# A change to a kernel

A Trainium2 kernel in raw Bass. Each change is traced through the code before it is run; then its result is given, and at the end why.

## The inputs

The reference program's inputs, by name, type and shape:

~~~text
x: float32 [4, 512, 128]
cond_1024: float32 [4, 128]
ctx_768: float32 [4, 77, 96]
L0_xcond_ln1_w: float32 [128]
L0_xcond_ln1_b: float32 [128]
L0_xcond_g1_w: float32 [128, 128]
L0_xcond_g1_b: float32 [128]
L0_xcond_b1_w: float32 [128, 128]
L0_xcond_b1_b: float32 [128]
L0_xcond_ln2_w: float32 [128]
L0_xcond_ln2_b: float32 [128]
L0_xcond_g2_w: float32 [128, 128]
L0_xcond_g2_b: float32 [128]
L0_xcond_b2_w: float32 [128, 128]
L0_xcond_b2_b: float32 [128]
L0_xcond_sa_wq: float32 [128, 1024]
L0_xcond_sa_wkv: float32 [128, 2048]
L0_xcond_sa_wo: float32 [1024, 128]
L0_xcond_sa_bo: float32 [128]
L0_xcond_ca_lnc_w: float32 [96]
L0_xcond_ca_lnc_b: float32 [96]
L0_xcond_ca_wq: float32 [128, 1024]
L0_xcond_ca_wkv: float32 [96, 2048]
L0_xcond_ca_wo: float32 [1024, 128]
L0_xcond_ca_bo: float32 [128]
L0_xcond_ff_w1: float32 [128, 512]
L0_xcond_ff_b1: float32 [512]
L0_xcond_ff_w2: float32 [512, 128]
L0_xcond_ff_b2: float32 [128]
L1_xcond_adaln_w: float32 [1152, 128]
L1_xcond_adaln_b: float32 [1152]
L1_xcond_qn_w: float32 [8]
L1_xcond_qn_b: float32 [8]
L1_xcond_kn_w: float32 [8]
L1_xcond_kn_b: float32 [8]
L1_xcond_ca_in_w: float32 [384, 128]
L1_xcond_ca_in_b: float32 [384]
L1_xcond_ca_out_w: float32 [128, 128]
L1_xcond_ca_out_b: float32 [128]
L1_xcond_cond_w: float32 [128, 96]
L1_xcond_cond_b: float32 [128]
L1_xcond_w1: float32 [512, 128]
L1_xcond_w3: float32 [512, 128]
L1_xcond_w2: float32 [128, 512]
L2_xcond_n1_w: float32 [128, 256]
L2_xcond_n1_b: float32 [256]
L2_xcond_n2_w: float32 [128, 256]
L2_xcond_n2_b: float32 [256]
L2_xcond_n3_w: float32 [128, 256]
L2_xcond_n3_b: float32 [256]
L2_xcond_q1: float32 [128, 1024]
L2_xcond_k1: float32 [128, 1024]
L2_xcond_v1: float32 [128, 1024]
L2_xcond_o1_w: float32 [1024, 128]
L2_xcond_o1_b: float32 [128]
L2_xcond_q2: float32 [128, 1024]
L2_xcond_k2: float32 [96, 1024]
L2_xcond_v2: float32 [96, 1024]
L2_xcond_o2_w: float32 [1024, 128]
L2_xcond_o2_b: float32 [128]
L2_xcond_ff_w1: float32 [128, 1024]
L2_xcond_ff_b1: float32 [1024]
L2_xcond_ff_w2: float32 [512, 128]
L2_xcond_ff_b2: float32 [128]
L3_xcond_W_ada: float32 [128, 768]
L3_xcond_b_ada: float32 [768]
L3_xcond_W_qkv: float32 [128, 384]
L3_xcond_b_qkv: float32 [384]
L3_xcond_W_proj: float32 [128, 128]
L3_xcond_b_proj: float32 [128]
L3_xcond_W_ctx: float32 [96, 128]
L3_xcond_b_ctx: float32 [128]
L3_xcond_W_q: float32 [128, 128]
L3_xcond_W_k: float32 [128, 128]
L3_xcond_W_v: float32 [128, 128]
L3_xcond_W_out: float32 [128, 128]
L3_xcond_b_out: float32 [128]
L3_xcond_W_fc1: float32 [128, 512]
L3_xcond_b_fc1: float32 [512]
L3_xcond_W_fc2: float32 [512, 128]
L3_xcond_b_fc2: float32 [128]
~~~

## The kernel

This version passes the check below. Parts that the changes do not touch are left out, as marked.

~~~python
from contextlib import ExitStack
import concourse.bass as bass
import concourse.mybir as mybir
import numpy as np
F32 = mybir.dt.float32
BF16 = mybir.dt.bfloat16
ACT = mybir.ActivationFunctionType
ALU = mybir.AluOpType
AXIS_X = mybir.AxisListType.X
P = 128
B, N, D = 4, 512, 128
NC, DC = 77, 96
H = 16
QT = N // P
FF = 4 * D
FC = FF // P
SLOTS = 2
EXP_LN_SET = 6
MOD_SCALES = ["L0g1", "L0g2", "L1sc_sa", "L1sc_ca", "L1sc_ff", "L2s1", "L2s2", "L2s3",
              "L3sc_msa", "L3sc_x", "L3sc_mlp"]
MOD_REST = ["L0b1", "L0b2", "L1sh_sa", "L1sh_ca", "L1sh_ff", "L2t1", "L2t2", "L2t3",
            "L3sh_msa", "L3sh_x", "L3sh_mlp", "L1ga_sa", "L1ga_ca", "L1ga_ff"]
MOD_DERIVED = ["L0A1", "L0B1", "L0A2", "L0B2", "L1gb_ca"]
MODS = MOD_SCALES + MOD_REST + MOD_DERIVED
NM = len(MOD_SCALES) + len(MOD_REST)
MOD = {n: i for i, n in enumerate(MODS)}
LN_MODS = {(0, 0): ("L0A1", "L0B1"), (0, 1): ("L0A1", "L0B1"), (0, 2): ("L0A2", "L0B2"),
           (1, 0): ("L1sc_sa", "L1sh_sa"), (1, 1): ("L1sc_ca", "L1sh_ca"), (1, 2): ("L1sc_ff", "L1sh_ff"),
           (2, 0): ("L2s1", "L2t1"), (2, 1): ("L2s2", "L2t2"), (2, 2): ("L2s3", "L2t3"),
           (3, 0): ("L3sc_msa", "L3sh_msa"), (3, 1): ("L3sc_x", "L3sh_x"), (3, 2): ("L3sc_mlp", "L3sh_mlp")}
LN_EPS = ["eps5", "eps6", "eps5", "eps6"]
VECS = (["eps5", "eps6", "lw1", "lb1", "lw2", "lb2", "cw", "cb", "L1cond_b", "L3b_ctx", "L1bo_ca",
# ... lines 33 to 37 left out
VEC = {n: i for i, n in enumerate(VECS)}
KEPT = [("avg", P), ("avg8", P), ("dsel", P), ("ones", 64), ("rope_c", N), ("rope_s", N),
# ... lines 40 to 47 left out
def offsets(pieces):
    at, out = 0, {}
    for name, n in pieces:
        out[name] = (at, n)
        at += n
    return out, at
KEPT_AT, KEPT_N = offsets(KEPT)
FIRST_N = KEPT_AT["L0ff1"][0]
WIDE_AT, WIDE_N = offsets(WIDE0)
WIDE2_N = 4 * 1024
class Attention:
    def __init__(self, layer, cross):
        self.layer, self.cross = layer, cross
        self.wide = layer in (0, 2)
        self.dh = 64 if self.wide else 8
        self.rope = layer == 0
        self.heads = 2 if self.wide else 4
        self.groups = H // self.heads
        self.keys = NC if cross else N
        self.tiles = [NC] if cross else [P] * QT
        self.scale = float(self.dh) ** -0.5
        self.name = f"L{layer}{'c' if cross else 's'}"
        self.vcols = H * (64 if self.wide else 32)
ATTENTIONS = [Attention(layer, cross) for layer in range(4) for cross in (False, True)]
class Group:
    def __init__(self, n, a, s, g):
        self.n, self.a, self.s, self.g = n, a, s, g
        self.region = self.half = self.small = self.before = self.start = self.fresh = self.first_user = None
    def q_tile(self, ring, j, low):
        if not self.a.wide:
            i = 4 * self.half
        elif self.a.cross:
            i = 4 * self.half + 2 * j + low
        else:
            i = 4 * j + low
        return ring[:, self.region, i, :]
    def k_tile(self, ring, small, j, low):
        if self.a.cross:
            if self.a.wide:
                return small[:, self.small, 2 * j + low, :]
            return ring[:, self.region, 4 * self.half + 1, j * NC:(j + 1) * NC]
        return ring[:, self.region, 4 * j + 2 + low if self.a.wide else 1 + j, :]
def make_groups():
    groups, region, half, start = [], 0, 0, 0
# ... lines 92 to 110 left out
class Step:
    def __init__(self, kind, a=None, s=None, G=None, j=None, t=None, c=None, ln=None, head_norm=False, layer=None,
                 part=None):
        self.kind, self.layer, self.G, self.j, self.t, self.c = kind, layer, G, j, t, c
        self.a, self.s = (G.a, G.s) if G is not None else (a, s)
        self.ln, self.head_norm, self.part = ln, head_norm, part
def dense_before(a, s):
    steps = [Step("mean", s=s, ln=(a.layer, int(a.cross))), Step("var", s=s, ln=(a.layer, int(a.cross)))]
    if a.layer == 1 and not a.cross:
        steps += [Step("mean", s=s, ln=(1, "qk"), head_norm=True), Step("var", s=s, ln=(1, "qk"), head_norm=True)]
    return steps + [Step("v", s=s, a=a, t=t, c=c) for t in range(len(a.tiles)) for c in range(a.vcols // 512)]
def feed_forward(layer, s):
    return ([Step("mean", s=s, ln=(layer, 2)), Step("var", s=s, ln=(layer, 2))]
            + [Step("up", s=s, layer=layer, c=c) for c in range(FC)] + [Step("down", s=s, layer=layer)])
def make_plan():
    groups = make_groups()
    ends = {G.n: G.start + G.a.heads * len(G.a.tiles) for G in groups}
    timed = []
    def put(time, order, step):
        timed.append((time, order, len(timed), step))
    project_at = {}
    for G in groups:
# ... lines 133 to 135 left out
        at = first - 5
# ... lines 137 to 144 left out
            for t in range(nmax):
                put(k, 1, Step("max", G=G, j=j, t=t))
                k += 1
            put(k - 1, 2, Step("shift", G=G, j=j))
        put(min(k, max(G.start - 1, k - 1)), 3, Step("rows", G=G))
        k = G.start
        for t in range(len(a.tiles)):
            for j in range(a.heads):
                put(k, 0 if G.n or k else 3.5, Step("scores", G=G, j=j, t=t))
                if j % 2:
                    put(k + 2, 2.5, Step("values", G=G, j=j - 1, t=t))
                k += 1
        put(k + 1 if a.wide else k + 2, 2.7, Step("norm", G=G))
        put(k + 3, 3, Step("out", G=G))
    for n, a in enumerate(ATTENTIONS):
        for s in range(SLOTS):
            steps = dense_before(a, s)
            own = [G for G in groups if G.a is a and G.s == s]
            if n:
                last = [G for G in groups if G.a is ATTENTIONS[n - 1] and G.s == s][-1]
                begin = ends[last.n] + 4
                if not a.cross:
                    steps = feed_forward(a.layer - 1, s) + steps
            elif s == 0:
                begin = -1000
            else:
                begin = 0
            end = project_at[own[0].n]
            spread(put, steps, begin, end)
    for s in range(SLOTS):
        last = [G for G in groups if G.a is ATTENTIONS[-1] and G.s == s][-1]
        spread(put, feed_forward(3, s), ends[last.n] + 4, ends[last.n] + 20)
    timed.sort(key=lambda x: x[:3])
    return in_order([st for _, _, _, st in timed])
def spread(put, steps, begin, end):
    ups = [n for n, st in enumerate(steps) if st.kind == "up"]
    span = max(end - begin, 1)
    for n, st in enumerate(steps):
        place = ups[0] if n in ups else n
        put(begin + int(span * place / len(steps)), 5, st)
def in_order(steps):
    done, out, waiting = set(), [], []
    def needs(st):
        if st.kind in ("mean", "project", "v"):
            a, s = st.a, st.s
            if st.kind == "project":
                return [("v", s, a.name)]
            if st.kind == "mean" and not st.head_norm:
                layer, stage = st.ln
                if stage == 0:
                    return [("down", layer - 1, s)] if layer else []
                return [("outs", s, f"L{layer}{'sc'[stage - 1]}")]
        if st.kind == "max":
            return [("project", st.G.n)]
        if st.kind == "shift":
            return [("max", st.G.n, st.j)]
        if st.kind == "rows":
            return [("shifts", st.G.n)]
        if st.kind == "scores":
            return [("rows", st.G.n)]
        if st.kind == "values":
            return [("scores", st.G.n, st.j + 1, st.t), ("v", st.s, st.a.name)]
        if st.kind == "norm":
            return [("values", st.G.n)]
        if st.kind == "out":
            return [("norm", st.G.n)]
        return []
    def gives(st):
        if st.kind == "v" and st.t == len(st.a.tiles) - 1 and st.c == st.a.vcols // 512 - 1:
            return ("v", st.s, st.a.name)
        if st.kind == "down":
            return ("down", st.layer, st.s)
        if st.kind == "out" and st.G.g == st.a.groups - 1:
            return ("outs", st.s, st.a.name)
        if st.kind == "project" and st.part == "k":
            return ("project", st.G.n)
        if st.kind == "max" and st.t == (0 if st.a.cross else QT - 1):
            return ("max", st.G.n, st.j)
        if st.kind == "shift" and st.j == st.a.heads - 1:
            return ("shifts", st.G.n)
        if st.kind == "rows":
            return ("rows", st.G.n)
        if st.kind == "scores":
            return ("scores", st.G.n, st.j, st.t)
        if st.kind == "values" and st.t == len(st.a.tiles) - 1 and st.j == st.a.heads - 2:
            return ("values", st.G.n)
        if st.kind == "norm":
            return ("norm", st.G.n)
        return None
    def lane(st):
        if st.kind in ("mean", "var", "up", "down", "v"):
            return "dense"
        return st.kind
    for st in steps:
        waiting.append(st)
        again = True
        while again:
            again, blocked, left = False, set(), []
            for x in waiting:
                if lane(x) in blocked or any(n not in done for n in needs(x)):
                    blocked.add(lane(x))
                    left.append(x)
                else:
                    out.append(x)
                    if gives(x) is not None:
                        done.add(gives(x))
                    again = True
            waiting = left
    assert not waiting
    return out
def number(plan):
    at, bank, kinds = {}, 0, {}
    for st in plan:
        a, G, kind = st.a, st.G, st.kind
        st.bank = bank
        if kind == "var":
            st.n = kinds["mean"] - 1
            at["ln", st.s, st.ln] = st.n
        else:
            st.n = kinds.get(kind, 0)
            kinds[kind] = st.n + 1
        if kind in ("mean", "var", "v", "rows", "out", "down"):
            bank += 1
        if kind == "up":
            bank += 2 if st.layer in (1, 2) else 1
        if kind == "project":
            bank += 2 if a.rope else 1
            st.clears = a.wide and st.part == "q"
            st.sets = G.fresh and st.part == "k"
            if st.clears or st.sets:
                kinds["prepared"] = kinds.get("prepared", 0) + 1
            st.prepared = kinds.get("prepared", 0)
            if a.rope:
                st.rope = kinds["rope"] = kinds.get("rope", -1) + 1
            at["project", G.n, st.part] = st
        if kind == "v":
            at["v", st.s, a.name] = st.bank
        if kind == "up":
            at["up"] = bank - 1
        if kind == "down":
            st.up = at["up"]
        if kind == "rows":
            at["rows", G.n] = st.bank
        if kind == "shift":
            at["shift", G.n, st.j] = st.n
            at["shift_n", st.n] = G
        if kind == "max":
            at["max", G.n, st.j] = st.n
        if kind == "scores":
            at["scores", G.n, st.j, st.t] = st.n
            at["scores_end", G.n] = st.n + 1
        if kind == "values":
            at["values", G.n] = st.n
        if kind == "norm":
            at["norm", G.n] = st.n
            at["norm_n", st.n] = st
            if not a.wide:
                st.narrow = kinds["narrow"] = kinds.get("narrow", -1) + 1
        assert kind != "scores" or st.n < 4 or kinds["values"] >= st.n // 2 - 1
        assert kind != "shift" or st.n < 8 or ("rows", at["shift_n", st.n - 8].n) in at
        if kind in ("mean", "out", "down"):
            st.x = at.get(("x", st.s))
        if kind in ("out", "down"):
            at["x", st.s] = st.bank
            if kind == "out":
                at["out", G.n] = st.bank
            else:
                at["down", st.layer, st.s] = st.bank
    return at
def build(nc, x_in, ctx_in, cond_in, vec_in, ident_in, mod_w_in, mod_b_in, cond_w_in, kept_in,
          self0_in, cross0_in, self2_in, cross2_in, out):
    plan = make_plan()
    at = number(plan)
    with ExitStack() as ctx:
        def sb(name, shape, dt=F32):
            return ctx.enter_context(nc.sbuf_tensor(name, shape, dt))
        def sem(name):
            return ctx.enter_context(nc.semaphore(name))
# ... lines 323 to 338 left out
        probs = sb("probs", [P, 4, N])
        heads_out, recip, unnormed = sb("heads_out", [P, 2, N]), sb("recip", [P, N]), sb("unnormed", [P, N])
        rope_a, rope_b = unnormed, sb("rope_b", [P, N])
        hidden = sb("hidden", [P, FC, N])
        general = [ctx.enter_context(nc.psum_tensor(f"general{i}", [P, N], F32)) for i in range(2)]
        max_bank = [ctx.enter_context(nc.psum_tensor(f"max_bank{i}", [P, N], F32)) for i in range(2)]
        score_bank = [ctx.enter_context(nc.psum_tensor(f"score_bank{i}", [P, N], F32)) for i in range(2)]
        value_bank = ctx.enter_context(nc.psum_tensor("value_bank", [P, N], F32))
        denom_bank = ctx.enter_context(nc.psum_tensor("denom_bank", [P, N], F32))
        def w(name, lo=0, n=None):
            first, width = KEPT_AT[name]
            return kept[:, first + lo:first + lo + (width if n is None else n)]
        def wide(a, name, lo, n):
            first = WIDE_AT[name][0] + lo
            return (wide_cross if a.cross else wide_self)[:, first:first + n]
        def v_col(name):
            return vec[:, VEC[name]:VEC[name] + 1]
        def mod(name, s):
            return cur[:, MOD[name], s:s + 1]
        def load_exp_ln():
            nc.scalar.add_instruction(mybir.InstLoadActFuncSet(
                act_func_set_id=EXP_LN_SET, name=nc.get_next_instruction_name(),
                engine=mybir.EngineType.Activation))
# ... lines 362 to 369 left out
        with nc.Block() as block:
# ... lines 371 to 387 left out
            @block.gpsimd
            def _(pool):
                nc.gpsimd.memset(shift_parts[:], 0.0).then_inc(setup_pool, 1)
                nc.gpsimd.memset(recip[:], 1.0 / DC).then_inc(setup_pool, 1)
                pool.wait_ge(setup_pool, 2)
                nc.gpsimd.memset(small[64:128, :, :, :], 0.0).then_inc(setup_pool, 1)
                pool.wait_ge(setup_pool, 3)
                nc.gpsimd.memset(small[64:66, :, 1, :], 1.0).then_inc(setup_pool, 1)
                nc.gpsimd.memset(small[96:98, :, 3, :], 1.0).then_inc(setup_pool, 1)
                pool.wait_ge(setup_pool, 5)
# ... lines 398 to 433 left out
            def _(act):
# ... lines 435 to 437 left out
                act.wait_ge(setup_vector, 12)
                nc.scalar.activation(hidden[:, 1, 0:NK4], hidden[:, 0, 0:NK4], ACT.Square).then_inc(setup_scalar, 1)
                act.wait_ge(setup_tensor, 3)
                nc.scalar.activation(hidden[:, 2, 0:NK4], general[1][:, 0:NK4], ACT.Ln,
                                     bias=v_col("eps5")).then_inc(setup_scalar, 1)
                act.wait_ge(setup_scalar, 3)
                nc.scalar.activation(hidden[:, 3, 0:NK4], hidden[:, 2, 0:NK4], ACT.Exp, scale=-0.5)\
                    .then_inc(setup_scalar, 1)
                act.wait_ge(setup_tensor, 4)
                nc.scalar.activation(ctx_all[:, 2, :], max_bank[0][:, 0:NK4], ACT.Identity,
                                     bias=v_col("L1cond_b")).then_inc(setup_scalar, 1)
                nc.scalar.activation(ctx_all[:, 3, :], max_bank[1][:, 0:NK4], ACT.Identity,
                                     bias=v_col("L3b_ctx")).then_inc(setup_scalar, 1)
                act.wait_ge(setup_scalar, 6)
            @block.tensor
            def _(pe):
# ... lines 454 to 461 left out
                nc.tensor.matmul(general[1][:, 0:NK4], recip[:, 0:P], ctx_all[:, 0, :], start=True,
                                 stop=True).then_inc(setup_tensor, 1)
                pe.wait_ge(setup_scalar, 2)
                nc.tensor.matmul(general[1][:, 0:NK4], recip[0:DC, 0:P], hidden[0:DC, 1, 0:NK4], start=True,
                                 stop=True).then_inc(setup_tensor, 1)
                for i in range(2):
                    last = nc.tensor.matmul(max_bank[i][:, 0:NK4], cond_w[:, i * P:(i + 1) * P],
# ... lines 469 to 478 left out
        values_done, hi_ready, split_done = sems["values_done"], sems["hi_ready"], sems["split_done"]
        rope_sum, operands_set = sems["rope_sum"], sems["operands_set"]
        unnormed_ready, denom_filled = sems["unnormed_ready"], sems["denom_filled"]
        recip_ready, heads_ready, squares_ready = sems["recip_ready"], sems["heads_ready"], sems["squares_ready"]
# ... lines 483 to 487 left out
        def bank_at(i):
            return general[i % 2]
        def wait_bank_free(eng, i):
            if i >= 2:
                eng.wait_ge(bank_done[i % 2], i // 2)
        def wait_bank_done(eng, i):
            eng.wait_ge(bank_done[i % 2], i // 2 + 1)
        def wait_x(eng, st):
            if st.x is None:
                eng.wait_ge(x_loaded, 16 * SLOTS)
            else:
                wait_bank_done(eng, st.x)
        def source(a, s, w_):
            if w_ == "k" and a.cross:
                kind = {0: 0, 2: 1, 1: 2, 3: 3}[a.layer]
                return ctx_cur[:, kind, s * NC:(s + 1) * NC]
            if a.layer == 1 and not a.cross:
                return vs[:, s, 0 if w_ == "q" else 1, 512:1024]
            return hs[:, s, :]
        def wait_source(eng, a, s):
            eng.wait_ge(h_ready, at["ln", s, (a.layer, int(a.cross))] + 1)
            if a.layer == 1 and not a.cross:
                eng.wait_ge(h_ready, at["ln", s, (1, "qk")] + 1)
        def wait_weights(eng, a):
            if a.wide:
                eng.wait_ge({"L0s": self0_loaded, "L0c": cross0_loaded, "L2s": self2_loaded,
                             "L2c": cross2_loaded}[a.name], 16)
        def wait_ring_free(eng, G):
            if G.before is not None:
                eng.wait_ge(scores_filled, at["scores_end", G.before.n])
        def has_bias(a):
            return a.name in ("L1c", "L3s")
        def last_out(n):
            return max(at["out", G.n] for G in (st.G for st in plan if st.kind == "out") if G.a is ATTENTIONS[n])
        def wait_output_banks_free(pe, a, n):
            if n:
                old = at["norm_n", n - 1]
                if old.a.wide or a.wide:
                    pe.wait_ge(heads_ready, n)
                else:
                    pe.wait_ge(unnormed_ready, old.narrow + 1)
        def up_weights(st):
            if st.layer == 1:
                return [w("L1w1", st.c * P, P), w("L1w3", st.c * P, P)]
            if st.layer == 2:
                return [w("L2ff1", FF + st.c * P, P), w("L2ff1", st.c * P, P)]
            return [w(f"L{st.layer}ff1", st.c * P, P)]
        with nc.Fori(0, B // SLOTS) as pair:
            with nc.Block() as block:
                @block.sync
                def _(sp):
                    for s in range(SLOTS):
                        sp.dma_start(xs[:, s, :], x_in[:, bass.ds((pair * SLOTS + s) * N, N)]).then_inc(x_loaded, 16)
# ... lines 541 to 546 left out
                    for s in range(SLOTS):
                        wait_bank_done(sp, at["down", 3, s])
                        sp.dma_start(out[:, bass.ds((pair * SLOTS + s) * N, N)], xs[:, s, :]).then_inc(stored, 16)
                    sp.wait_ge(stored, 16 * SLOTS)
                    sp.wait_ge(reloaded, 2 * 16)
                @block.tensor
                def _(pe):
                    pe.wait_ge(slots_ready, 2)
                    for st in plan:
                        a = st.a
                        i = st.bank
                        if st.kind == "mean":
# ... lines 559 to 564 left out
                            nc.tensor.matmul(bank_at(i)[:], w("avg8" if st.head_norm else "avg"), src,
                                             start=True, stop=True).then_inc(bank_filled, 1)
                        elif st.kind == "var":
                            pe.wait_ge(squares_ready, st.n + 1)
                            wait_bank_free(pe, i)
                            nc.tensor.matmul(bank_at(i)[:], w("avg8" if st.head_norm else "avg"), squared[:],
                                             start=True, stop=True).then_inc(bank_filled, 1)
                        elif st.kind == "v":
                            pe.wait_ge(h_ready, at["ln", st.s, (a.layer, int(a.cross))] + 1)
                            wait_weights(pe, a)
                            wait_bank_free(pe, i)
# ... lines 576 to 599 left out
                        elif st.kind == "max":
                            G, j = st.G, st.j
                            if j == 0 and st.t == 0:
                                keys = at["project", G.n, "k"]
                                pe.wait_ge(split_done, keys.n + 1)
                                if keys.prepared:
                                    pe.wait_ge(operands_set, keys.prepared)
                            if st.n >= 2:
                                pe.wait_ge(max_reduced, st.n - 1)
# ... lines 609 to 618 left out
                        elif st.kind == "rows":
                            pe.wait_ge(shift_split, at["shift", st.G.n, a.heads - 1] + 1)
                            wait_bank_free(pe, i)
                            for j in range(a.heads):
# ... lines 623 to 628 left out
                        elif st.kind == "scores":
                            G, j = st.G, st.j
                            if st.t == 0 and j == 0:
                                wait_bank_done(pe, at["rows", G.n])
                            if st.n >= 2:
                                pe.wait_ge(probs_ready, st.n - 1)
# ... lines 635 to 641 left out
                        elif st.kind == "values":
                            n, nk = at["scores", st.G.n, st.j, st.t], a.tiles[st.t]
                            first, last_tile = st.t == 0, st.t == len(a.tiles) - 1
                            if first and st.j == 0:
                                if st.G.g == 0:
                                    wait_bank_done(pe, at["v", st.s, a.name])
                                wait_output_banks_free(pe, a, at["norm", st.G.n])
                            pe.wait_ge(probs_ready, n + 2)
                            pair_of = [(j, a.heads * st.G.g + j, probs[0:nk, (n + j - st.j) % 4, :])
                                       for j in (st.j, st.j + 1)]
                            width = 64 if a.wide else 32
                            for j, h, prob in pair_of:
                                last = nc.tensor.matmul(value_bank[width * j:width * (j + 1), :],
                                                        vs[0:nk, st.s, st.t, h * width:(h + 1) * width], prob,
                                                        start=first, stop=last_tile)
                            if a.wide:
                                for j, h, prob in pair_of:
                                    last = nc.tensor.matmul(denom_bank[64 * j:64 * j + 64, :], w("ones")[0:nk, :],
                                                            prob, start=first, stop=last_tile)
                            last.then_inc(values_done, 1)
                        elif st.kind == "norm" and not a.wide:
                            pe.wait_ge(unnormed_ready, st.narrow + 1)
                            if st.n >= 1:
                                pe.wait_ge(recip_ready, st.n)
                            nc.tensor.matmul(denom_bank[:], w("dsel"), unnormed[:], start=True, stop=True)\
                                .then_inc(denom_filled, 1)
                        elif st.kind == "out":
                            norm = at["norm", st.G.n]
                            pe.wait_ge(heads_ready, norm + 1)
                            wait_bank_free(pe, i)
                            g = st.G.g
                            left = wide(a, "wo", g * P, P) if a.wide else w(a.name + "_wo", g * P, P)
                            nc.tensor.matmul(bank_at(i)[:], left, heads_out[:, norm % 2, :],
                                             start=True, stop=True).then_inc(bank_filled, 1)
                        elif st.kind == "up":
                            pe.wait_ge(h_ready, at["ln", st.s, (st.layer, 2)] + 1)
# ... lines 678 to 683 left out
                        elif st.kind == "down":
                            wait_bank_free(pe, i)
                            wait_bank_done(pe, st.up)
                            name = {0: "L0ff2", 1: "L1w2", 2: "L2ff2", 3: "L3ff2"}[st.layer]
                            for c in range(FC):
# ... lines 689 to 692 left out
                def _(act):
                    chain = [0]
                    def link(ins):
                        chain[0] += 1
                        ins.then_inc(scalar_chain, 1)
                        act.wait_ge(scalar_chain, chain[0])
                    load_exp_ln()
                    act.wait_ge(slots_ready, 2)
                    for st in plan:
                        a = st.a
                        i = st.bank
                        if st.kind == "mean":
                            wait_bank_done(act, i)
                            if st.n >= 1:
                                act.wait_ge(normed_ready, st.n)
                            nc.scalar.activation(squared[:], centred[:], ACT.Square).then_inc(squares_ready, 1)
                        elif st.kind == "var":
                            act.wait_ge(bank_filled, i + 1)
                            if st.n >= 1:
                                act.wait_ge(normed_ready, st.n)
                            eps = "eps6" if st.head_norm else LN_EPS[st.ln[0]]
                            nc.scalar.activation(rstd[:], bank_at(i)[:], ACT.Ln, bias=v_col(eps))\
                                .then_inc(bank_done[i % 2], 1)
                            wait_bank_done(act, i)
                            nc.scalar.activation(rstd[:], rstd[:], ACT.Exp, scale=-0.5).then_inc(rstd_ready, 1)
                            act.wait_ge(normed_ready, st.n + 1)
                            if st.head_norm:
                                nc.scalar.activation(vs[:, st.s, 0, 512:1024], centred[:], ACT.Identity,
# ... lines 721 to 728 left out
                        elif st.kind == "v" and a.wide:
                            act.wait_ge(bank_filled, i + 1)
                            n = a.tiles[st.t]
                            nc.scalar.activation(vs[0:n, st.s, st.t, st.c * 512:(st.c + 1) * 512],
                                                 bank_at(i)[0:n, :], ACT.Identity).then_inc(bank_done[i % 2], 1)
                        elif st.kind == "project":
                            n, part = (a.keys if st.part == "k" else N), st.part
                            hi = his[:, st.n % 2, 0:n]
                            if st.n >= 2:
                                act.wait_ge(split_done, st.n - 1)
                            if a.rope:
                                act.wait_ge(rope_sum, st.rope + 1)
                                nc.scalar.activation(hi, rope_a[:, 0:n], ACT.Identity).then_inc(hi_ready, 1)
                                continue
                            act.wait_ge(bank_filled, i + 1)
                            if a.wide:
                                nc.scalar.activation(hi, bank_at(i)[:, 0:n], ACT.Identity).then_inc(hi_ready, 1)
                            else:
                                bias = v_col(f"{a.name}_b{part}m_{st.G.g}") if has_bias(a) else 0.0
                                nc.scalar.activation(hi, bank_at(i)[:, 0:n], ACT.Identity,
                                                     scale=v_col(part + "mask"), bias=bias).then_inc(hi_ready, 1)
                        elif st.kind == "rows" and a.wide:
                            act.wait_ge(bank_filled, i + 1)
                            for j in range(2):
                                last = nc.scalar.activation(st.G.q_tile(ring, j, 1)[64:128, :],
                                                            bank_at(i)[64:128, :], ACT.Identity)
                            last.then_inc(bank_done[i % 2], 1)
                        elif st.kind == "scores":
                            nk = a.tiles[st.t]
                            act.wait_ge(scores_filled, st.n + 1)
                            if st.n >= 4:
                                act.wait_ge(values_done, st.n // 2 - 1)
                            nc.scalar.activation(probs[0:nk, st.n % 4, :], score_bank[st.n % 2][0:nk, :], ACT.Exp,
                                                 scale=a.scale).then_inc(probs_ready, 1)
                        elif st.kind == "norm":
                            if st.n >= 1:
                                act.wait_ge(heads_ready, st.n)
                            act.wait_ge(values_done, at["values", st.G.n] + 1)
                            if not a.wide:
                                nc.scalar.activation(unnormed[:], value_bank[:], ACT.Identity)\
                                    .then_inc(unnormed_ready, 1)
                                act.wait_ge(denom_filled, st.narrow + 1)
                            link(nc.scalar.activation(recip[:], denom_bank[:], ACT.Ln))
                            nc.scalar.activation(recip[:], recip[:], ACT.Exp, scale=-1.0).then_inc(recip_ready, 1)
                        elif st.kind == "up":
                            func = {0: ACT.Gelu, 1: ACT.Silu, 2: ACT.Gelu, 3: ACT.Gelu_apprx_tanh}[st.layer]
                            bias = {0: f"L0ff_b1_{st.c}", 2: f"L2ff_g_{st.c}", 3: f"L3ff_b1_{st.c}"}
                            act.wait_ge(bank_filled, i + 1)
                            nc.scalar.activation(hidden[:, st.c, :], bank_at(i)[:], func,
                                                 bias=v_col(bias[st.layer]) if st.layer in bias else 0.0)\
                                .then_inc(bank_done[i % 2], 1)
                            if st.c == FC - 1:
                                load_exp_ln()
                @block.vector
                def _(dve):
                    chain = [0]
                    def link(ins):
                        chain[0] += 1
                        ins.then_inc(vector_chain, 1)
                        dve.wait_ge(vector_chain, chain[0])
# ... lines 789 to 792 left out
                    for st in plan:
# ... lines 794 to 806 left out
                        elif st.kind == "v" and not a.wide:
# ... lines 808 to 810 left out
                            nc.vector.tensor_tensor(vs[0:n, st.s, st.t, 0:512], bank_at(i)[0:n, :], bias[0:n, :],
                                                    ALU.add).then_inc(bank_done[i % 2], 1)
                        elif st.kind == "project":
                            G, part = st.G, st.part
# ... lines 815 to 817 left out
                            if a.rope:
                                if st.n >= 1:
                                    dve.wait_ge(split_done, st.n)
                                    dve.wait_ge(hi_ready, st.n)
                                    dve.wait_ge(rope_sum, st.rope)
                                for k, (product, table) in enumerate(((rope_a, "rope_c"), (rope_b, "rope_s"))):
                                    dve.wait_ge(bank_filled, i + k + 1)
# ... lines 825 to 856 left out
                            elif part == "k":
                                if st.sets:
                                    dve.wait_ge(operands_set, st.prepared)
                                for j in range(4):
                                    rows = slice(32 * j, 32 * j + 32)
# ... lines 862 to 924 left out
                def _(pool):
                    chain = [0]
                    def link(ins):
                        chain[0] += 1
                        ins.then_inc(pool_chain, 1)
                        pool.wait_ge(pool_chain, chain[0])
                    for st in plan:
# ... lines 932 to 934 left out
                        G = st.G
# ... lines 936 to 966 left out
                def _(pool):
                    for s in sems.values():
                        pool.sem_clear(s)
def rows128(m):
    return np.concatenate([m, np.zeros((P - m.shape[0], m.shape[1]), m.dtype)]) if m.shape[0] < P else m
def chunks(m):
    return m.reshape(-1, P, m.shape[1]).transpose(1, 0, 2).reshape(P, -1)
def head_blocks(m, copies):
    out = np.zeros((m.shape[0], H, 32), m.dtype)
    for c in copies:
        out[:, :, c:c + 8] = m.reshape(-1, H, 8)
    return out.reshape(m.shape[0], H * 32)
STACK = (8, 16, 24)
LOW_OF_Q, LOW_OF_K = 24, 16
def swap_pairs(m):
    return m.reshape(m.shape[0], -1, 2)[:, :, ::-1].reshape(m.shape)
def out_rows(m):
    out = np.zeros((4, 4, 32, P), m.dtype)
    out[:, :, 0:8, :] = m.reshape(4, 4, 8, P)
    return out.reshape(4, P, P).transpose(1, 0, 2).reshape(P, 4 * P)
def bias_groups(b, copies, ones=False):
    m = head_blocks(b.reshape(1, P), copies).reshape(4, P)
    if ones:
        m = m.copy()
        m.reshape(4, 4, 32)[:, :, 0:2] = 1.0
    return m
def kernel(**inputs):
    import concourse.bacc as bacc
    from concourse.bass_utils import run_bass_kernel_spmd
    I = {n: np.asarray(v) for n, v in inputs.items()}
# ... lines 997 to 1022 left out
    for n in ("qn_w", "qn_b", "kn_w", "kn_b"):
        vec[n] = np.tile(L1[n], H)
# ... lines 1025 to 1033 left out
        for i, part in enumerate("qk"):
# ... lines 1035 to 1040 left out
    def v_bias(b):
        m = head_blocks(b.reshape(1, P), (0,)).copy()
        m.reshape(H, 32)[:, 8] = 1.0
        return np.repeat(m, P, 0)
# ... lines 1045 to 1051 left out
    rope_c = np.tile(np.repeat(np.cos(ang).T, 2, 0), (2, 1)).astype(f32)
    sign = np.tile(np.array([-1.0, 1.0], f32), P // 2)[:, None]
    rope_s = (np.tile(np.repeat(np.sin(ang).T, 2, 0), (2, 1)) * sign).astype(f32)
# ... lines 1055 to 1073 left out
    def wide_weights(q, k, v, o, swapped):
        parts = [rows128(q), rows128(k), rows128(v), chunks(o)]
        if swapped:
            parts += [rows128(swap_pairs(q)), rows128(swap_pairs(k))]
        return np.concatenate(parts, 1)
# ... lines 1079 to 1092 left out
    args = [nc.dram_tensor(n, a.shape, mybir.dt.from_np(a.dtype), kind="ExternalInput").ap()
            for n, a in arrays.items()]
    out = nc.dram_tensor("out", (P, B * N), F32, kind="ExternalOutput").ap()
# ... lines 1096 to 1099 left out
~~~

## The check

Each version is built for the chip and then run in the instruction-level simulator with its race detector on. The run must end, and the outputs must be finite and agree with the reference within bounds. A version can fail by a data race, a semaphore race, a deadlock, NaN or inf, wrong values, a read of memory that it has not written, or a refusal by the build. The simulator fills memory that was never written with NaN and refuses most reads of bytes that still belong to an earlier tile. The race detector takes semaphore waits and drains, with what follows from them, as order. Queue order serves between TensorE's matmuls and transposes, except in the row-tile case below; on another engine it does not order a compute instruction's write after an earlier compute instruction's read, whatever the distance. It also counts as data races, when nothing orders them, two engines on one PSUM bank and 32-partition quadrant, reads included; two matmuls from different row tiles of one tiling mode into one bank and quadrant; and two Pool instructions in which different Q7 cores both read or both write the same 16 partitions, the cores being counted from each operand's start partition. A wait on an engine's compute instruction covers its earlier compute instructions. Most reads of SBUF or PSUM bytes last written under another tensor's name are refused, padding included.

## Change 1, to the kernel above

~~~diff
--- before.py
+++ after.py
@@ -16,6 +16,9 @@
 FC = FF // P
 SLOTS = 2
 EXP_LN_SET = 6
+GENERAL = 2
+PRICE, AHEAD, IDLE_WEIGHT = 20.0, 60, 0.3
+MODEL = [0]
 MOD_SCALES = ["L0g1", "L0g2", "L1sc_sa", "L1sc_ca", "L1sc_ff", "L2s1", "L2s2", "L2s3",
               "L3sc_msa", "L3sc_x", "L3sc_mlp"]
 MOD_REST = ["L0b1", "L0b2", "L1sh_sa", "L1sh_ca", "L1sh_ff", "L2t1", "L2t2", "L2t3",
@@ -154,6 +157,8 @@
                 if j % 2:
                     put(k + 2, 2.5, Step("values", G=G, j=j - 1, t=t))
                 k += 1
+        if not a.wide:
+            put(k + 1, 2.6, Step("copy", G=G))
         put(k + 1 if a.wide else k + 2, 2.7, Step("norm", G=G))
         put(k + 3, 3, Step("out", G=G))
     for n, a in enumerate(ATTENTIONS):
@@ -175,82 +180,229 @@
         last = [G for G in groups if G.a is ATTENTIONS[-1] and G.s == s][-1]
         spread(put, feed_forward(3, s), ends[last.n] + 4, ends[last.n] + 20)
     timed.sort(key=lambda x: x[:3])
-    return in_order([st for _, _, _, st in timed])
+    return in_order([(time, st) for time, _, _, st in timed])
 def spread(put, steps, begin, end):
     ups = [n for n, st in enumerate(steps) if st.kind == "up"]
     span = max(end - begin, 1)
     for n, st in enumerate(steps):
         place = ups[0] if n in ups else n
         put(begin + int(span * place / len(steps)), 5, st)
+def lane(st):
+    return "dense" if st.kind in ("mean", "var", "up", "down", "v") else st.kind
+SIGNAL = 130
+FP32_512, TILE64, TILE32, BF16_512 = 860, 455, 235, 216
+VECTOR, SCALAR, REDUCE, COPY = 600, 480, 600, 200
+class Clock:
+    def __init__(self):
+        self.free = dict(pe=0.0, act=0.0, dve=0.0, pool=0.0)
+        self.when = {}
+        self.banks = 0
+        self.heads = 0
+        self.count = {}
+    def get(self, *keys):
+        return max([self.when.get(k, 0.0) for k in keys] + [0.0])
+    def try_step(self, st):
+        free, new, idle = dict(self.free), {}, [0.0]
+        now = self.free["pe"]
+        banks = [self.banks]
+        a, G, kind, s = st.a, st.G, st.kind, st.s
+        def use(engine, ready, ns):
+            start = max(free[engine], ready)
+            loss = max(0.0, start - max(free[engine], now))
+            idle[0] += loss if engine == "pe" else IDLE_WEIGHT * loss
+            free[engine] = start + ns
+            return start + ns + SIGNAL
+        def get(*keys):
+            return max([new[k] if k in new else self.when.get(k, 0.0) for k in keys] + [0.0])
+        def product(ready, ns):
+            i = banks[0]
+            banks[0] += 1
+            return use("pe", max(ready, get(("bank", i - GENERAL))), ns), ("bank", i)
+        def part(ns, n):
+            return 50 + (ns - 50) * n / N
+        if kind == "mean":
+            f, b = product(get(("x", s)) if not st.head_norm else get(("h", s)), FP32_512)
+            new[b] = use("dve", max(f, get("h_last")), VECTOR)
+            new["squares"] = use("act", new[b], SCALAR)
+        elif kind == "var":
+            f, b = product(get("squares"), FP32_512)
+            new[b] = use("act", f, SCALAR + 80)
+            r = use("act", new[b], SCALAR)
+            r = use("dve", r, VECTOR)
+            new["h", s] = new["h_last"] = use("act", r, (1 + st.head_norm) * (SCALAR + 220))
+        elif kind == "v":
+            f, b = product(0 if a.cross else get(("h", s)), FP32_512)
+            new[b] = new["v", s] = use("act", f, SCALAR) if a.wide else use("dve", f, VECTOR)
+        elif kind == "project":
+            n = a.keys if st.part == "k" else N
+            ready = 0 if a.cross and st.part == "k" else get(("h", s))
+            filled = [product(ready, part(FP32_512, n)) for _ in range(1 + a.rope)]
+            if a.wide and st.part == "q" or G.fresh and st.part == "k":
+                new["prepared"] = use("pool", 0, 2 * 462)
+            if a.rope:
+                for f, b in filled:
+                    new[b] = use("dve", f, part(490, n))
+                r = use("pool", get(filled[0][1], filled[1][1]), part(1225, n))
+                r = use("act", r, part(430, n))
+                r = use("dve", r, part(490, n))
+            else:
+                f, b = filled[0]
+                r = use("act", f, part(SCALAR, n))
+                r = new[b] = use("dve", r, part(490, n))
+            new["split", G.n] = use("dve", r, 6 * part(COPY, n) if a.wide else 4 * part(COPY, n) * (st.part == "k"))
+        elif kind == "max":
+            n = self.count.get("max", 0)
+            if a.cross:
+                ns = QT * (1 + a.wide) * 35
+            else:
+                ns = (1 + a.wide) * BF16_512
+            f = use("pe", get(("split", G.n), "prepared", ("max", n - 2)), ns)
+            new["max", n] = new["maxed", G.n, st.j] = use("dve", f, part(REDUCE, QT * NC if a.cross else N))
+        elif kind == "shift":
+            r = use("dve", get(("maxed", G.n, st.j)), 72)
+            new["shift", G.n] = use("dve", r, 72)
+        elif kind == "rows":
+            f, b = product(get(("shift", G.n)), 25 * QT * a.heads)
+            new[b] = new["rows", G.n] = use("act", f, 2 * SCALAR) if a.wide else use("dve", f, VECTOR)
+        elif kind == "scores":
+            n = self.count.get("scores", 0)
+            f = use("pe", get(("rows", G.n), ("probs", n - 2)), (1 + a.wide) * BF16_512)
+            new["probs", n] = use("act", max(f, get(("values", n // 2 - 2))), SCALAR)
+        elif kind == "values":
+            n = self.count.get("values", 0)
+            f = get(("probs", 2 * n + 1), ("v", s))
+            if st.t == 0 and st.j == 0:
+                f = max(f, get("output_free"))
+            new["values", n] = new["values_last"] = use("pe", f, 4 * TILE64 if a.wide else 2 * TILE32)
+        elif kind == "copy":
+            new["output_free"] = new["unnormed"] = use("act", get("values_last", "heads_last"), SCALAR)
+        elif kind == "norm":
+            if a.wide:
+                f = get("values_last", "heads_last")
+            else:
+                f = use("pe", get("unnormed"), FP32_512)
+            f = use("act", f, SCALAR)
+            f = use("act", f, SCALAR)
+            new["heads", G.n] = new["heads_last"] = use("dve", f, VECTOR)
+            if a.wide:
+                new["output_free"] = new["heads_last"]
+        elif kind == "out":
+            f, b = product(get(("heads", G.n)), FP32_512)
+            new[b] = new["x", s] = use("dve", f, VECTOR)
+        elif kind == "up":
+            f, b = product(get(("h", s)), FP32_512)
+            new[b] = new["hidden"] = use("act", f, SCALAR + 100 + 1200 * (st.c in (0, FC - 1)))
+            if st.layer in (1, 2):
+                f, b = product(get(("h", s)), FP32_512)
+                new[b] = new["hidden"] = use("dve", f, VECTOR)
+        elif kind == "down":
+            f, b = product(get("hidden"), 4 * FP32_512)
+            new[b] = new["x", s] = use("dve", f, VECTOR)
+        return idle[0], free, new, banks[0]
+    def take(self, st, tried):
+        _, self.free, new, self.banks = tried
+        self.when.update(new)
+        self.count[st.kind] = self.count.get(st.kind, 0) + 1
 def in_order(steps):
-    done, out, waiting = set(), [], []
+    done, clock = set(), Clock()
+    lanes = {}
+    for time, st in steps:
+        lanes.setdefault(lane(st), []).append((time, st))
+    lanes = {k: v[::-1] for k, v in lanes.items()}
+    counts = {}
     def needs(st):
-        if st.kind in ("mean", "project", "v"):
-            a, s = st.a, st.s
-            if st.kind == "project":
-                return [("v", s, a.name)]
-            if st.kind == "mean" and not st.head_norm:
+        G, kind = st.G, st.kind
+        n = counts.get(kind, 0)
+        if kind in ("mean", "project", "v"):
+            if kind == "project":
+                out = [("v", st.s, st.a.name)]
+                if G.before is not None:
+                    out.append(("scores", G.before.n, st.a.heads))
+                    out[-1] = ("scored", G.before.n)
+                return out
+            if kind == "mean" and not st.head_norm:
                 layer, stage = st.ln
                 if stage == 0:
-                    return [("down", layer - 1, s)] if layer else []
-                return [("outs", s, f"L{layer}{'sc'[stage - 1]}")]
-        if st.kind == "max":
-            return [("project", st.G.n)]
-        if st.kind == "shift":
-            return [("max", st.G.n, st.j)]
-        if st.kind == "rows":
-            return [("shifts", st.G.n)]
-        if st.kind == "scores":
-            return [("rows", st.G.n)]
-        if st.kind == "values":
-            return [("scores", st.G.n, st.j + 1, st.t), ("v", st.s, st.a.name)]
-        if st.kind == "norm":
-            return [("values", st.G.n)]
-        if st.kind == "out":
-            return [("norm", st.G.n)]
+                    return [("down", layer - 1, st.s)] if layer else []
+                return [("outs", st.s, f"L{layer}{'sc'[stage - 1]}")]
+        if kind == "max":
+            return [("project", G.n)]
+        if kind == "shift":
+            out = [("max", G.n, st.j)]
+            if n >= 8:
+                out.append(("rows of shift", n - 8))
+            return out
+        if kind == "rows":
+            return [("shifts", G.n)]
+        if kind == "scores":
+            return [("rows", G.n)] + ([("values n", n // 2 - 2)] if n >= 4 else [])
+        if kind == "values":
+            out = [("scores", G.n, st.j + 1, st.t), ("v", st.s, st.a.name)]
+            if st.t == 0 and st.j == 0 and G.n:
+                out.append(("norm" if st.a.wide else "free", G.n - 1))
+            return out
+        if kind == "copy":
+            return [("values", G.n)] + ([("norm", G.n - 1)] if G.n else [])
+        if kind == "norm":
+            out = [("values", G.n)] if st.a.wide else [("copied", G.n)]
+            return out + ([("out", G.n - 2)] if G.n >= 2 else [])
+        if kind == "out":
+            return [("norm", G.n)]
         return []
     def gives(st):
-        if st.kind == "v" and st.t == len(st.a.tiles) - 1 and st.c == st.a.vcols // 512 - 1:
-            return ("v", st.s, st.a.name)
-        if st.kind == "down":
-            return ("down", st.layer, st.s)
-        if st.kind == "out" and st.G.g == st.a.groups - 1:
-            return ("outs", st.s, st.a.name)
-        if st.kind == "project" and st.part == "k":
-            return ("project", st.G.n)
-        if st.kind == "max" and st.t == (0 if st.a.cross else QT - 1):
-            return ("max", st.G.n, st.j)
-        if st.kind == "shift" and st.j == st.a.heads - 1:
-            return ("shifts", st.G.n)
-        if st.kind == "rows":
-            return ("rows", st.G.n)
-        if st.kind == "scores":
-            return ("scores", st.G.n, st.j, st.t)
-        if st.kind == "values" and st.t == len(st.a.tiles) - 1 and st.j == st.a.heads - 2:
-            return ("values", st.G.n)
-        if st.kind == "norm":
-            return ("norm", st.G.n)
-        return None
-    def lane(st):
-        if st.kind in ("mean", "var", "up", "down", "v"):
-            return "dense"
-        return st.kind
-    for st in steps:
-        waiting.append(st)
-        again = True
-        while again:
-            again, blocked, left = False, set(), []
-            for x in waiting:
-                if lane(x) in blocked or any(n not in done for n in needs(x)):
-                    blocked.add(lane(x))
-                    left.append(x)
-                else:
-                    out.append(x)
-                    if gives(x) is not None:
-                        done.add(gives(x))
-                    again = True
-            waiting = left
-    assert not waiting
+        G, kind, n = st.G, st.kind, counts.get(st.kind, 0)
+        if kind == "v" and st.t == len(st.a.tiles) - 1 and st.c == st.a.vcols // 512 - 1:
+            return [("v", st.s, st.a.name)]
+        if kind == "down":
+            return [("down", st.layer, st.s)]
+        if kind == "out":
+            return [("out", G.n)] + ([("outs", st.s, st.a.name)] if G.g == st.a.groups - 1 else [])
+        if kind == "project" and st.part == "k":
+            return [("project", G.n)]
+        if kind == "max" and st.t == (0 if st.a.cross else QT - 1):
+            return [("max", G.n, st.j)]
+        if kind == "shift":
+            group_of_shift[n] = G.n
+            return [("shifts", G.n)] if st.j == st.a.heads - 1 else []
+        if kind == "rows":
+            return [("rows", G.n)] + [("rows of shift", m) for m, g in group_of_shift.items() if g == G.n]
+        if kind == "scores":
+            last = st.j == st.a.heads - 1 and st.t == len(st.a.tiles) - 1
+            return [("scores", G.n, st.j, st.t)] + ([("scored", G.n)] if last else [])
+        if kind == "values":
+            last = st.t == len(st.a.tiles) - 1 and st.j == st.a.heads - 2
+            return [("values n", n)] + ([("values", G.n)] if last else [])
+        if kind == "copy":
+            return [("copied", G.n), ("free", G.n)]
+        if kind == "norm":
+            return [("norm", G.n)] + ([("free", G.n)] if st.a.wide else [])
+        return []
+    group_of_shift, out = {}, []
+    while any(lanes.values()):
+        best = None
+        soonest = min(v[-1][0] for v in lanes.values() if v)
+        for name, queue in lanes.items():
+            if not queue:
+                continue
+            time, st = queue[-1]
+            if time > soonest + AHEAD or any(n not in done for n in needs(st)):
+                continue
+            tried = clock.try_step(st)
+            price = tried[0] + PRICE * (time - soonest)
+            if best is None or price < best[0]:
+                best = (price, name, st, tried)
+        if best is None:
+            for name, queue in lanes.items():
+                if queue and all(n in done for n in needs(queue[-1][1])):
+                    if best is None or queue[-1][0] < best[0]:
+                        best = (queue[-1][0], name, queue[-1][1], clock.try_step(queue[-1][1]))
+        _, name, st, tried = best
+        lanes[name].pop()
+        clock.take(st, tried)
+        done.update(gives(st))
+        counts[st.kind] = counts.get(st.kind, 0) + 1
+        out.append(st)
+    MODEL[0] = max(clock.free.values())
     return out
 def number(plan):
     at, bank, kinds = {}, 0, {}
@@ -298,8 +450,8 @@
         if kind == "norm":
             at["norm", G.n] = st.n
             at["norm_n", st.n] = st
-            if not a.wide:
-                st.narrow = kinds["narrow"] = kinds.get("narrow", -1) + 1
+        if kind == "copy":
+            at["copy", G.n] = st.n
         assert kind != "scores" or st.n < 4 or kinds["values"] >= st.n // 2 - 1
         assert kind != "shift" or st.n < 8 or ("rows", at["shift_n", st.n - 8].n) in at
         if kind in ("mean", "out", "down"):
@@ -525,7 +677,7 @@
                 if old.a.wide or a.wide:
                     pe.wait_ge(heads_ready, n)
                 else:
-                    pe.wait_ge(unnormed_ready, old.narrow + 1)
+                    pe.wait_ge(unnormed_ready, at["copy", old.G.n] + 1)
         def up_weights(st):
             if st.layer == 1:
                 return [w("L1w1", st.c * P, P), w("L1w3", st.c * P, P)]
@@ -660,7 +812,8 @@
                                                             prob, start=first, stop=last_tile)
                             last.then_inc(values_done, 1)
                         elif st.kind == "norm" and not a.wide:
-                            pe.wait_ge(unnormed_ready, st.narrow + 1)
+                            narrow = at["copy", st.G.n]
+                            pe.wait_ge(unnormed_ready, narrow + 1)
                             if st.n >= 1:
                                 pe.wait_ge(recip_ready, st.n)
                             nc.tensor.matmul(denom_bank[:], w("dsel"), unnormed[:], start=True, stop=True)\
@@ -760,14 +913,19 @@
                                 act.wait_ge(values_done, st.n // 2 - 1)
                             nc.scalar.activation(probs[0:nk, st.n % 4, :], score_bank[st.n % 2][0:nk, :], ACT.Exp,
                                                  scale=a.scale).then_inc(probs_ready, 1)
+                        elif st.kind == "copy":
+                            act.wait_ge(values_done, at["values", st.G.n] + 1)
+                            before = at["norm", st.G.n] - 1
+                            if before >= 0:
+                                act.wait_ge(heads_ready, before + 1)
+                            nc.scalar.activation(unnormed[:], value_bank[:], ACT.Identity).then_inc(unnormed_ready, 1)
                         elif st.kind == "norm":
                             if st.n >= 1:
                                 act.wait_ge(heads_ready, st.n)
-                            act.wait_ge(values_done, at["values", st.G.n] + 1)
-                            if not a.wide:
-                                nc.scalar.activation(unnormed[:], value_bank[:], ACT.Identity)\
-                                    .then_inc(unnormed_ready, 1)
-                                act.wait_ge(denom_filled, st.narrow + 1)
+                            if a.wide:
+                                act.wait_ge(values_done, at["values", st.G.n] + 1)
+                            else:
+                                act.wait_ge(denom_filled, at["copy", st.G.n] + 1)
                             link(nc.scalar.activation(recip[:], denom_bank[:], ACT.Ln))
                             nc.scalar.activation(recip[:], recip[:], ACT.Exp, scale=-1.0).then_inc(recip_ready, 1)
                         elif st.kind == "up":
~~~

### Trace

1. Hunks in order.
   - Constants `GENERAL`, `PRICE`, `AHEAD`, `IDLE_WEIGHT`, `MODEL`: host only.
   - `make_plan`: a new `Step("copy", G=G)` for each narrow group, time k+1, order 2.6, before `norm` (2.7).
   - `in_order`: rewritten as a greedy chooser over lanes with a `Clock` cost model; `lane` moves out; `needs` and `gives` grow.
   - `number`: `st.narrow` goes, `at["copy", G.n] = st.n` comes.
   - `wait_output_banks_free` and PE `norm`: the `unnormed_ready` count now comes from `at["copy", ...]`.
   - ACT: `unnormed[:] <- value_bank[:]` moves from `norm` into the `copy` step, with its own waits; `norm` waits `values_done` only when wide. No new buffer, bank or semaphore.

2. Does the planner itself run? `lanes` holds reversed lists, so `queue[-1]` is the earliest step. Feed-forward steps have `a=None` and `G=None`; `try_step` for mean, var, up and down reads only `st.head_norm`, `st.layer`, `st.c` and `s`. `needs` for mean reads `st.ln`; `v` falls through to `return []`. `gives` returns a list everywhere, and `done.update(gives(st))` takes it. `group_of_shift` is assigned before the loop that calls `gives`. `product` calls `get`, which is defined before any call. The odd line `out[-1] = ("scored", G.before.n)` replaces a tuple nobody gives with one that the last `scores` of the group gives. No name is missing.

3. Can the planner get stuck, leaving `best` as None? The extra needs are: project on `scored` of `G.before`, shift n on rows of shift n-8, scores n on values n//2-2, values on norm or copy of group n-1, copy on its own group's values and on norm n-1, and norm on out n-2 and, when narrow, on its own group's copy. Each points to an earlier group, to an earlier stage of the same group or, for scores, to the values of earlier scores steps. Dense lane order is still the timed order. The group builder and part of `make_plan` are left out, so lane order by group rests on the timings that the earlier FIFO lanes also used. No printed cycle appears.

4. Can the emitted order deadlock the engines? PE, ACT, DVE and Pool all walk one plan, so the waits between steps are safe if each names a step already placed.
   - Scores n=4: ACT waits `values_done` ≥ 1; `needs` gives ("values n", 0). Scores n=9: `values_done` ≥ 3, needs value index 2. Both match.
   - Scores on PE wait `probs_ready` ≥ n-1, from an earlier scores step in the lane.
   - Values at a group's start: with either group wide, `heads_ready` ≥ n, needing norm n-1. A wide current group asks for ("norm", G.n-1). A narrow current group asks for ("free", G.n-1), which a wide predecessor gives at its norm and a narrow one at its copy, matching `at["copy", old.G.n] + 1`.
   - Copy of group n: ACT waits `heads_ready` ≥ n, and norm n-1 is required first.
   - Narrow norm: PE waits `unnormed_ready`, with ("copied", G.n) required.
   - Project: `wait_ring_free` is met through `scored`.
   - Out waits `heads_ready` norm+1, placed earlier.
   - `wait_bank_free` for bank i names bank i-2, numbered earlier; a two-bank step still reaches only earlier banks or its own.
   The asserts in `number` on values and shift counts hold through the same needs.

5. Do counts agree after `st.narrow` is gone? Copies come in group order, so copy number c is the c-th narrow group. PE increments `denom_filled` once per narrow norm, and ACT waits `at["copy"] + 1`: first narrow group 1, a middle one c+1, the last equals the total. `unnormed_ready` is incremented once per copy. At group n, `at["norm", G.n] - 1` is the preceding norm, so the wait is `heads_ready` ≥ n. Equal to the former counts.

6. Does the early copy overwrite `unnormed` too soon? The previous readers are PE's dsel matmul and presumably DVE's norm multiply, whose lines are left out. `heads_ready` n comes from DVE norm n-1, which follows `recip_ready`, which follows the Ln that waited `denom_filled`. Both readers are ordered by that one wait. The wait also covers DVE's reading of `value_bank` in a preceding wide group.

7. Does releasing `value_bank` at the copy create a bank conflict? The next narrow values wait `unnormed_ready`, fired when the ACT read completes; the Trainium skill states that engine-attached increments fire on completion. If the next group is wide it waits `heads_ready`, which also protects `denom_bank`. For narrow norm n, PE writes `denom_bank` after `recip_ready` n, hence after the earlier Ln read. `recip` is rewritten only after `heads_ready` st.n.

8. `rope_a = unnormed`: could a rope projection collide with a copy? Rope belongs to layer 0 only. A copy of narrow group n waits for norm n-1; every layer 0 group with a lower number has then gone through projection, scores and values. Pool's and ACT's use of `rope_a` precedes `hi_ready`, split, max and scores on that path. The name of the tensor is the same, so no foreign-name read arises. The next pair starts after the block ends.

9. Freer ordering of dense work: do buffers reused per slot stay ordered?
   - `hs`: the next layer norm needs `outs` or `down` of the slot, so its projections, v and up matmuls are done.
   - `vs`: v follows the mean in the dense lane; PE waits `h_ready`, after the earlier outs and values of that slot.
   - `hidden`: an up matmul of the other slot sits after the earlier down on PE, and ACT waits `bank_filled`, covering it.
   - `squared`: guarded by `normed_ready`, and `centred` by DVE's wait on `h_ready`; mean and var keep their dense sequence, so `kinds["mean"] - 1` remains right.
   - `heads_out`: two slots; norm n now requires out n-2 in the plan. DVE's own wait is left out.
   - `probs`: four slots, guarded by `values_done`.

10. Activation tables: ups were contiguous before, and now a scores Exp may fall between two ups, ahead of `load_exp_ln()` at `st.c == FC - 1`. Would Exp run under the Gelu set? The Trainium skill says a missing function gives wrong values with no fault, but also that a back-end pass puts a load before every activation that needs one. No printed line loads a Gelu or Silu set, so the kernel already leans on that insertion; an interleaved Exp gets its load likewise, at a cost in time only.

11. Semaphore races: `bank_done` parities are incremented by ACT and DVE in a new mix, yet matmul i+2 waits bank i's release before its own evacuation can increment. A count of i//2+1 can therefore be met only by bank i's evacuation. The other touched counters keep a single incrementing engine.

12. Weighing: no printed line gives a failure. The riskiest new access is ACT's `unnormed[:] <- value_bank[:]` in the copy step, closed by `act.wait_ge(heads_ready, before + 1)` and `values_done`. What remains is whether some left-out wait, such as one around `small` or the shifts, leans on the old step order. The forecast is a pass.

Verdict before the run: it passes the check (chance of passing: 80 in 100).

### Result

The version passed the check.

## Why change 1 passed

A near version deadlocked:

~~~text
DeadlockException: Deadlock detected!
simulate(): machine quiescent with 8 timeline(s) still parked — deadlock:
  Core 0: PE waits for DVE, DVE waits for PE.
  The program has branches, so an instruction said to be still to come may never run.
  Core 0: PE is stuck at I-4618 (EventSemaphore, just before kernel.py:806): heads_ready (Sem125) is 47 and must be >= 48. DVE I-12454 (TensorTensor, kernel.py:1051) adds 1 on each pass of its loop, and DVE is stuck in that loop at I-15471; 95 more instructions would add to it.
[cut]
~~~

From that version to this one:

~~~diff
--- before.py
+++ after.py
@@ -340,5 +340,5 @@
             out = [("scores", G.n, st.j + 1, st.t), ("v", st.s, st.a.name)]
             if st.t == 0 and st.j == 0 and G.n:
-                out.append(("free", G.n - 1))
+                out.append(("norm" if st.a.wide else "free", G.n - 1))
             return out
         if kind == "copy":
~~~

The change lets a narrow group's `value_bank` be released at its `copy` step, before its `norm`, and lets the planner place steps freely. The place that could break most easily is the first `values` step of a wide group that follows a narrow one. There PE executes `if old.a.wide or a.wide: pe.wait_ge(heads_ready, n)`, so the preceding group's norm must already stand earlier in the plan. The line that keeps this true is `out.append(("norm" if st.a.wide else "free", G.n - 1))`.

The near version had `("free", G.n - 1)` for every group. A narrow predecessor gives `free` at its copy, so a wide group's `values` could be emitted ahead of that norm. PE then waits for a norm whose dsel matmul, `nc.tensor.matmul(denom_bank[:], w("dsel"), unnormed[:], ...)`, is later in PE's own queue. ACT needs `denom_filled` from that matmul, and the DVE increment depends on the result.

The message fits: PE is stuck because `heads_ready` is 47 and must be at least 48, and DVE waits for PE. Counted back from the hunk that starts at line 812, `kernel.py:806` is the `value_bank` matmul of a `values` step. The pair is a wide group after a narrow one, since only there does the differing line change anything: a wide predecessor gives `free` at its norm in both versions. The deciding rule comes from the code: engines walk one plan in order, so a wait is never met if its producer needs an instruction that stands behind the wait in the waiting engine's own queue.

On a chip. No chip run of this version is shown, and a pass in the simulator leaves that open.

The trace in hindsight. The forecast was right. Step 4 decided it: it matched the wide wait on `heads_ready` ≥ n to ("norm", G.n-1), exactly the line that separates the near version. Step 11's "The other touched counters keep a single incrementing engine" agrees with the printed increments of `unnormed_ready` (ACT) and `denom_filled` (PE), and with the message's DVE increment of `heads_ready`. Step 6 ("presumably DVE's norm multiply"), step 9 ("DVE's own wait is left out") and step 3 (group builder) rested on unprinted lines. Step 12's doubt about left-out waits around `small` or the shifts is settled for the simulator by the pass.

To carry over. When a planner's dependency table is loosened, check each engine wait in the emitted code, for every combination of kinds in neighbouring groups, against a dependency that forces the producer earlier in the plan.
